# A change to a kernel

A Trainium2 kernel in Tile for eight cores. Each change is traced through the code before it is run; then its result is given, and at the end why.

## The inputs

From the reference program:

~~~python
kernel_name = 'mk_conv_preact_d1_conv_nchw64_r2_faa51e'
_drawn_inputs = setup_float32
def setup_float32(seed: int=0):
    np.random.seed(seed)
    _w = jnp.asarray
    def _rec_inputs():
        import jax
        import jax.numpy as jnp
        _gk = jax.random.key(0)
        x = 7.22e-05 + 1 * jax.random.normal(jax.random.fold_in(_gk, 1), (32, 32, 32, 32), jnp.float32)
        return x
    x = _rec_inputs()
    def _L0_conv_setup():
        import jax, jax.numpy as jnp
        import numpy as np
        PS = 8
        E = 8
        def patchify(x, ps):
            B, C, h, w = x.shape
            nv, nh = (h // ps, w // ps)
            xp = jnp.pad(x, ((0, 0), (0, 0), (1, 1), (1, 1)))
            k = ps + 2
            iv = jnp.arange(nv)[:, None] * ps + jnp.arange(k)[None, :]
            ih = jnp.arange(nh)[:, None] * ps + jnp.arange(k)[None, :]
            win = xp[:, :, iv[:, None, :, None], ih[None, :, None, :]]
            return win.reshape(B * nv * nh, C, k, k)
        def unpatchify(y, h, w, ps):
            y = y[:, :, 1:-1, 1:-1]
            nv, nh = (h // ps, w // ps)
            C = y.shape[1]
            p = y.reshape(-1, C, nv * nh, ps * ps)
            B = p.shape[0]
            p = p.transpose(0, 1, 3, 2)
            p = p.reshape(B, C, ps, ps, nv, nh)
            p = p.transpose(0, 1, 4, 2, 5, 3)
            return p.reshape(B, C, h, w)
        key = jax.random.key(0)
        k1, k2, k3 = jax.random.split(key, 3)
        C = 32
        x = jax.random.normal(k1, (32, C, 32, 32), dtype=jnp.float32)
        Wg = jax.random.normal(k2, (C, E), dtype=jnp.float32) * 0.05
        bg = jnp.zeros((E,), dtype=jnp.float32)
        Wexp = jax.random.normal(k3, (E, C, C, 3, 3), dtype=jnp.float32) * 0.05
        bexp = jnp.zeros((E, C), dtype=jnp.float32)
        return {'x': x, 'Wg': Wg, 'bg': bg, 'Wexp': Wexp, 'bexp': bexp}
    _L0_conv_all = _L0_conv_setup()
    _L0_conv_in = {k: v for k, v in _L0_conv_all.items() if k in ('Wg', 'bg', 'Wexp', 'bexp')}
    del _L0_conv_all
    return {'x': x, 'L0_conv_Wg': _L0_conv_in['Wg'], 'L0_conv_bg': _L0_conv_in['bg'], 'L0_conv_Wexp': _L0_conv_in['Wexp'], 'L0_conv_bexp': _L0_conv_in['bexp']}
def setup_float32(seed=0):
    import zlib
    import numpy as np
    out = dict(_drawn_inputs(seed))
    spreads = {'L0_conv_bg': (0.0, 0.1), 'L0_conv_bexp': (0.0, 0.8)}
    factors = {}
    for name, (base, spread) in spreads.items():
        noise = np.random.default_rng([zlib.crc32(name.encode()), seed]).standard_normal(out[name].shape)
        drawn = base * np.exp(spread * noise) if base else spread * noise
        out[name] = jnp.asarray(drawn.astype(out[name].dtype))
    for name, factor in factors.items():
        out[name] = (out[name] * factor).astype(out[name].dtype)
    return out
def setup_inputs():
    return {k: jnp.asarray(v).astype(jnp.bfloat16) for k, v in setup_float32(0).items()}
~~~

## The kernel

This version passes the check below.

~~~python
import numpy as np
import ml_dtypes
import concourse.tile as tile
import concourse.bass as bass
from concourse import mybir
from concourse.libnrt import (
    PhysicalAddress,
    get_dma_mask_from_physical,
    logical_to_physical_core_id,
)
BF = mybir.dt.bfloat16
F32 = mybir.dt.float32
A = mybir.AluOpType
AF = mybir.ActivationFunctionType
AX = mybir.AxisListType
def input_shard_spec():
    return {"x": (("core_a", "core_b", "hbm"), None, None, None)}
def _consts():
    eye = np.eye(128, dtype=np.float32)
    c8 = np.zeros((128, 8), np.float32)
    ind = np.zeros((128, 8, 5, 5), np.float32)
    seln = np.zeros((128, 2, 100), np.float32)
    dmask = np.zeros((128, 2, 25), np.float32)
    cnt = np.zeros((128, 5, 5), np.float32)
    for p in range(128):
        c8[p, p % 8] = 1.0
        for k in range(8):
            h, w = (128 * k + p) // 32, (128 * k + p) % 32
            for nv in range(5):
                for nh in range(5):
                    if 8 * nv - 1 <= h <= 8 * nv + 8 and 8 * nh - 1 <= w <= 8 * nh + 8:
                        ind[p, k, nv, nh] = 1.0
        b, c0 = p // 32, p % 32
        for n0 in range(25):
            m = 25 * c0 + n0
            dn = m // 32 - (25 * c0) // 32
            dmask[p, dn, n0] = 0.01
            seln[p, dn, 4 * (m // 32) + b] = 1.0
    cnt[:] = ind.sum(axis=(0, 1))[None]
    tie = np.tile(np.arange(8, 0, -1, dtype=np.float32), (128, 1))
    cb = np.concatenate([eye, c8, ind.reshape(128, 200)], axis=1)
    cf = np.concatenate(
        [seln.reshape(128, 200), cnt.reshape(128, 25), dmask.reshape(128, 50), tie], axis=1
    )
    return cb.astype(ml_dtypes.bfloat16), cf.astype(np.float32)
def kernel(tc, ins, outs):
    nc = tc.nc
    x, wexp, bexp = ins["x"], ins["L0_conv_Wexp"], ins["L0_conv_bexp"]
    wg, bg = ins["L0_conv_Wg"], ins["L0_conv_bg"]
    out = outs[0]
    cb_np, cf_np = _consts()
    cbd = nc.inline_tensor(cb_np, name="cbd")
    cfd = nc.inline_tensor(cf_np, name="cfd")
    V, S, G, T = nc.vector, nc.scalar, nc.gpsimd, nc.tensor
    D = nc.dram_tensor("win_scratch", [800, 400], BF)
    D2 = nc.dram_tensor("wg_scratch", [3200, 8], BF)
    E = mybir.EngineType
    with (
        tc.sbuf_pool(name="sb", bufs=1) as sb,
        tc.psum_pool(name="pc", bufs=8) as pc,
        tc.manual_schedule(engines={E.PE, E.Activation, E.DVE, E.Pool, E.SP}),
    ):
        def bank():
            return pc.tile([128, 512], F32, name="ps")
        xt = sb.tile([128, 1024], BF, name="xt")
        cb = sb.tile([128, 336], BF, name="cb")
        cf = sb.tile([128, 283], F32, name="cf")
        wt = sb.tile([128, 576], BF, name="wt")
        wgs = sb.tile([128, 25, 8], BF, name="wgs")
        bgr = sb.tile([100, 8], BF, name="bgr")
        bm = sb.tile([64, 32], BF, name="bm")
        xw = sb.tile([128, 5, 5, 10, 10], BF, name="xw")
        wv = wexp.rearrange("e co ci kh kw -> (e co ci kh kw)").rearrange(
            "(ec r f) -> r ec f", r=2, f=576
        )
        eps = sb.tile([128, 1], F32, name="eps")
        V.memset(eps[:], 1e-5)
        for k in range(2):
            nc.sync.dma_start(
                out=xt[:, 512 * k:512 * k + 512],
                in_=x.rearrange("b c h w -> (b c) (h w)")[:, 512 * k:512 * k + 512],
            )
        nc.sync.dma_start(out=cb[:], in_=cbd[:, :])
        nc.sync.dma_start(
            out=D2[:, :].rearrange("(n c) e -> n (c e)", n=100),
            in_=wg[:, :].rearrange("c e -> (c e)").unsqueeze(0).to_broadcast([100, 256]),
        )
        nc.sync.dma_start(out=cf[:], in_=cfd[:, :])
        G.memset(bm[:], 0.0)
        G.memset(xw[:].rearrange("p v h r c -> p (v h r c)"), 0.0)
        for r in range(2):
            nc.sync.dma_start(out=wt[64 * r:64 * r + 64, :], in_=wv[r])
        nc.sync.dma_start(out=wgs[:], in_=D2[:, :].rearrange("(p n) e -> p n e", n=25))
        nc.gpsimd.dma_start(out=bgr[:], in_=bg[:].unsqueeze(0).to_broadcast([100, 8]))
        nc.gpsimd.dma_start(out=bm[0:64:8, :], in_=bexp[:, :])
        xr = sb.tile([128, 2, 2, 256], BF, name="xr")
        xrv = x.rearrange("(h l) (k c) (v i) w -> k l (c v) h (i w)", l=2, k=2, v=4)
        for k in range(2):
            for l in range(2):
                nc.gpsimd.dma_start(out=xr[64 * l:64 * l + 64, k], in_=xrv[k, l])
        eye = cb[:, 0:128]
        c8 = cb[:, 128:136]
        ind = cb[:, 136:336].rearrange("p (k n) -> p k n", k=8)
        seln = cf[:, 0:200].rearrange("p (d n) -> p d n", d=2)
        cnt = cf[:, 200:225]
        dmask = cf[:, 225:275].rearrange("p (d n) -> p d n", d=2)
        tie = cf[0:100, 275:283]
        warm = sb.tile([128, 2], F32, name="warm")
        S.activation(warm[:, 0:1], eps[:], AF.Sqrt)
        xT = sb.tile([128, 8, 128], BF, name="xT")
        st = sb.tile([128, 2, 6], F32, name="st")
        mv = sb.tile([128, 2], F32, name="mv")
        sd = sb.tile([128, 1], F32, name="sd")
        rs = sb.tile([128, 1], F32, name="rs")
        nmr = sb.tile([128, 1], F32, name="nmr")
        q = sb.tile([128, 25], F32, name="q")
        xps = []
        for k2 in range(2):
            ps = bank()
            xps.append(ps)
            for k in range(4):
                kk = 4 * k2 + k
                T.matmul(
                    ps[:, 128 * k:128 * k + 128], xt[:, 128 * kk:128 * kk + 128], eye,
                    start=(k == 0), stop=(k == 3), skip_group_check=True,
                )
        for k in range(2):
            V.bn_stats(out=st[:, k, :], in_=xt[:, 512 * k:512 * k + 512])
        V.bn_aggr(out=mv[:], in_=st[:])
        def xt_evac(k2):
            S.activation(
                xT[:, 4 * k2:4 * k2 + 4, :],
                xps[k2][:].rearrange("p (k m) -> p k m", k=4),
                AF.Copy,
            )
        S.activation(sd[:], mv[:, 1:2], AF.Sqrt, bias=eps[:])
        xt_evac(0)
        V.reciprocal(rs[:], sd[:])
        V.tensor_scalar(
            out=nmr[:], in0=mv[:, 0:1], scalar1=rs[:], scalar2=-1.0, op0=A.mult, op1=A.mult
        )
        xv = xt[:].rearrange("p (v r h j) -> p v h r j", v=4, r=8, h=4)
        def norm(eng, o_, i_):
            eng.tensor_scalar(
                out=o_, in0=i_, scalar1=mv[:, 0:1], scalar2=rs[:], op0=A.subtract, op1=A.mult
            )
        G_halo = (xw[:, 0:4, 0:3, 1:9, 9], xv[:, :, 1:4, :, 0])
        norm(G, *G_halo)
        for nv in range(3):
            norm(V, xw[:, nv, 0:4, 1:9, 1:9], xv[:, nv])
        S.activation(xw[:, 3, 0:4, 1:9, 1:9], xv[:, 3], AF.Identity, bias=nmr[:], scale=rs[:])
        xt_evac(1)
        Fp = bank()
        for k in range(8):
            T.matmul(Fp[:, 0:25], xT[:, k, :], ind[:, k, :], start=(k == 0), stop=(k == 7))
        norm(V, xw[:, 0:4, 1:5, 1:9, 0], xv[:, :, :, :, 7])
        V.tensor_copy(xw[:, 1:5, :, 0, :], xw[:, 0:4, :, 8, :])
        S.activation(xw[:, 0:3, :, 9, :], xw[:, 1:4, :, 1, :], AF.Copy)
        V.tensor_scalar(out=q[:], in0=cnt, scalar1=mv[:, 0:1], scalar2=None, op0=A.mult)
        S.activation(warm[:, 1:2], sd[:], AF.Exp)
        Z = sb.tile([96, 25, 4, 10, 10], BF, name="Z")
        Dw = D[:, :].rearrange("(c n) (b f) -> b c n f", n=25, b=4)
        Dr = D[:, :].rearrange("(n c) f -> c n f", c=32)
        for k, (c0, c1) in enumerate(((0, 17), (17, 32))):
            for b in range(4):
                eng = nc.sync
                eng.dma_start(
                    out=Dw[b, c0:c1],
                    in_=xw[32 * b + c0:32 * b + c1].rearrange("p v h r c -> p (v h) (r c)"),
                )
        for n0, n1 in ((0, 13), (13, 25)):
            for kh in range(3):
                nc.sync.dma_start(
                    out=Z[32 * kh:32 * kh + 32, n0:n1].rearrange("p n b r c -> p n (b r c)")[
                        :, :, 0:380
                    ],
                    in_=Dr[:, n0:n1, 10 * kh:10 * kh + 380],
                )
        Fc = sb.tile([128, 25], F32, name="Fc")
        V.tensor_tensor(out=Fc[:], in0=Fp[:, 0:25], in1=q[:], op=A.subtract)
        Fm = sb.tile([128, 2, 25], F32, name="Fm")
        V.scalar_tensor_tensor(
            out=Fm[:], in0=Fc[:].unsqueeze(1).to_broadcast([128, 2, 25]), scalar=rs[:],
            in1=dmask, op0=A.mult, op1=A.mult,
        )
        pr1 = sb.tile([128, 2, 8, 25], F32, name="pr1")
        V.tensor_tensor(
            out=pr1[:],
            in0=Fm[:].unsqueeze(2).to_broadcast([128, 2, 8, 25]),
            in1=wgs[:].rearrange("p n e -> p e n").unsqueeze(1).to_broadcast([128, 2, 8, 25]),
            op=A.mult,
        )
        pr2 = sb.tile([128, 2, 8], F32, name="pr2")
        V.tensor_reduce(out=pr2[:], in_=pr1[:], axis=AX.X, op=A.add)
        lgp = bank()
        for d in range(2):
            T.matmul(
                lgp[0:100, 0:8], seln[:, d, :], pr2[:, d, :], start=(d == 0), stop=(d == 1)
            )
        lg = sb.tile([100, 8], F32, name="lg")
        V.tensor_tensor(out=lg[:], in0=lgp[0:100, 0:8], in1=bgr[:], op=A.add)
        mx = sb.tile([100, 1], F32, name="mx")
        V.tensor_reduce(out=mx[:], in_=lg[:], axis=AX.X, op=A.max)
        nmx = sb.tile([100, 1], F32, name="nmx")
        S.activation(nmx[:], mx[:], AF.Copy, scale=-1.0)
        ex = sb.tile([100, 8], F32, name="ex")
        sm = sb.tile([100, 1], F32, name="sm")
        S.activation(ex[:], lg[:], AF.Exp, bias=nmx[:], accum_out=sm[:])
        eq = sb.tile([100, 8], F32, name="eq")
        V.scalar_tensor_tensor(
            out=eq[:], in0=lg[:], scalar=mx[:], in1=tie, op0=A.is_ge, op1=A.mult
        )
        m2 = sb.tile([100, 1], F32, name="m2")
        V.tensor_reduce(out=m2[:], in_=eq[:], axis=AX.X, op=A.max)
        pr = sb.tile([100, 1], F32, name="pr")
        V.reciprocal(pr[:], sm[:])
        ohr = sb.tile([100, 2, 8, 8], BF, name="ohr")
        V.tensor_scalar(
            out=ohr[:],
            in0=eq[:].unsqueeze(1).unsqueeze(3).to_broadcast([100, 2, 8, 8]),
            scalar1=m2[:], scalar2=None, op0=A.is_equal,
        )
        dg = sb.tile([100, 100], BF, name="dg")
        S.activation(dg[:], eye[0:100, 0:100], AF.Copy, scale=pr[:])
        ohp = bank()
        T.matmul(ohp[:, 0:100], ohr[:].rearrange("p r e c -> p (r e c)"), dg[:])
        oh = sb.tile([128, 100], BF, name="oh")
        S.activation(oh[:], ohp[:, 0:100], AF.Copy)
        PR = ((0, 52), (52, 100))
        BD = []
        for k, (p0, p1_) in enumerate(PR):
            t = sb.tile([128, 8, p1_ - p0], BF, name=f"BD{k}")
            BD.append(t)
        def block_diag(k):
            p0, p1_ = PR[k]
            n_ = p1_ - p0
            V.tensor_tensor(
                out=BD[k][:],
                in0=ohp[:, p0:p1_].unsqueeze(1).to_broadcast([128, 8, n_]),
                in1=c8.unsqueeze(2).to_broadcast([128, 8, n_]),
                op=A.mult,
            )
        WS = [
            sb.tile([96, 3, 32, p1_ - p0], BF, name=f"WS{k}") for k, (p0, p1_) in enumerate(PR)
        ]
        Y = sb.tile([128, 2, 832], BF, name="Y")
        YT = sb.tile([128, 2, 2, 256], BF, name="YT")
        recv = sb.tile([128, 2, 2, 8, 256], BF, name="recv")
        alt = [0]
        def select(k, kw):
            np_ = PR[k][1] - PR[k][0]
            for qq in range(2):
                pss = [bank() for _ in range(2)]
                for kh in range(3):
                    for r in range(2):
                        o = qq * 288 + kh * 3 + kw
                        T.matmul(
                            pss[r][32 * kh:32 * kh + 32, 0:8 * np_],
                            wt[64 * r:64 * r + 64, o:o + 280:9],
                            BD[k][64 * r:64 * r + 64, :, :],
                            start=True, stop=True, skip_group_check=True,
                            tile_position=(64 * r, 32 * kh),
                        )
                for r in range(2):
                    src = pss[r][0:96, 0:8 * np_].rearrange("p (c n) -> p c n", c=8)
                    dst = WS[k][:, kw, :, :].rearrange("p (c s) n -> p s c n", s=4)[
                        :, 2 * r + qq
                    ]
                    if alt[0] % 9 in (0, 2, 4, 6, 8):
                        S.activation(dst, src, AF.Copy)
                    else:
                        V.tensor_copy(dst, src)
                    alt[0] += 1
        def slots(k):
            base = 13 * k
            ls = [
                [(base + 4 * g + j, b, j) for j in range(4)] for g in range(3) for b in range(4)
            ]
            if k == 0:
                ls.append([(12, b, b) for b in range(4)])
            return ls
        Bs = sb.tile([128, 25], F32, name="Bs")
        def bias():
            Bp = bank()
            for k in range(2):
                for j in range(4):
                    T.matmul(
                        Bp[32 * j:32 * j + 32, 13 * k:13 * k + 12],
                        bm[:],
                        oh[0:64, 52 * k:52 * k + 48].rearrange(
                            "p (g j b) -> p j g b", g=3, j=4
                        )[:, j],
                        start=True, stop=True, skip_group_check=True,
                    )
            for j in range(4):
                T.matmul(
                    Bp[32 * j:32 * j + 32, 12:13], bm[:], oh[0:64, 48 + j:49 + j],
                    start=True, stop=True, skip_group_check=True,
                )
            V.tensor_copy(Bs[:], Bp[:, 0:25])
        yps = {}
        def conv(k, g):
            sl = slots(k)[4 * g:4 * g + 4]
            if g % 2 == 0:
                yps[k, g // 2] = bank()
            yp = yps[k, g // 2]
            o = 256 * (g % 2)
            w = 64 * len(sl)
            for i, ps_ in enumerate(sl):
                for kw in range(3):
                    for n, b, lane in ps_:
                        T.matmul(
                            yp[32 * lane:32 * lane + 32, o + 64 * i:o + 64 * i + 64],
                            WS[k][:, kw, :, 4 * n + b - PR[k][0]],
                            Z[:, n, b, 0:8, kw:kw + 8],
                            start=(kw == 0), stop=(kw == 2), skip_group_check=True,
                            tile_position=(0, 32 * lane),
                        )
            s0 = 13 * k + 4 * g
            if len(sl) == 1:
                S.activation(
                    Y[:, k, 768:832], yp[:, o:o + 64], AF.Identity, bias=Bs[:, s0:s0 + 1]
                )
                return
            V.tensor_tensor(
                out=Y[:, k, 256 * g:256 * g + w].rearrange("p (g f) -> p g f", f=64),
                in0=yp[:, o:o + w].rearrange("p (g f) -> p g f", f=64),
                in1=Bs[:, s0:s0 + len(sl)].unsqueeze(2).to_broadcast([128, len(sl), 64]),
                op=A.add,
            )
        tps = {}
        def turn_12(k):
            for b in range(4):
                o, bl = 64 * (b // 2), b % 2
                l = 32 * b
                c = 384 if k == 0 else 0
                T.matmul(
                    tps[k][bl][o:o + 64, c:c + 16], Y[l:l + 32, 0, 768:832],
                    eye[l:l + 32, l + 16 * k:l + 16 * k + 16],
                    start=True, stop=True, skip_group_check=True,
                    tile_position=(l, o),
                )
        def turn(k, g):
            if g == 0:
                tps[k] = [bank(), bank()]
            for b in range(4):
                o, bl = 64 * (b // 2), b % 2
                c = 128 * g + 16 * k
                T.matmul(
                    tps[k][bl][o:o + 64, c:c + 128],
                    Y[:, k, 64 * (4 * g + b):64 * (4 * g + b) + 64],
                    eye,
                    start=True, stop=True, skip_group_check=True,
                )
        def turn_out(k):
            turn_12(k)
            for bl in range(2):
                dst = YT[:, k, bl, :].rearrange("p (c v n) -> p c v n", c=16, v=4)
                src = tps[k][bl][:, 0:400].rearrange("p (c v n) -> p c v n", c=16, v=5)[
                    :, :, 0:4, 0:4
                ]
                if bl == 0:
                    S.activation(dst, src, AF.Relu)
                else:
                    V.tensor_scalar(out=dst, in0=src, scalar1=0.0, scalar2=None, op0=A.max)
        fps = {}
        def resid(k):
            fp = fps[k] = bank()
            T.matmul(
                fp[:], eye, xr[:, k].rearrange("p h f -> p (h f)"),
                start=True, stop=False, skip_group_check=True,
            )
        def fin(k):
            fp = fps[k]
            for nh in range(4):
                for bl in range(2):
                    T.matmul(
                        fp[64 * bl:64 * bl + 64, :].rearrange(
                            "p (b i m j) -> p m b i j", b=2, i=8, m=4
                        )[:, nh],
                        YT[:, k, bl, nh::4],
                        eye,
                        start=False, stop=(nh == 3), skip_group_check=True,
                    )
            V.tensor_copy(recv[:, k, 0, 0, :], fp[:, 0:256])
            S.activation(recv[:, k, 1, 0, :], fp[:, 256:512], AF.Copy)
        with tc.collective(
            replica_groups=[list(range(8))], shared_outs=[recv[:]], sems=4
        ) as cc:
            block_diag(0)
            block_diag(1)
            for kw in range(3):
                select(0, kw)
            bias()
            for kw in range(3):
                select(1, kw)
            resid(0)
            for g in range(4):
                conv(0, g)
            for g in range(3):
                turn(0, g)
            turn_out(0)
            conv(1, 0)
            fin(0)
            resid(1)
            conv(1, 1)
            conv(1, 2)
            for g in range(3):
                turn(1, g)
            turn_out(1)
            fin(1)
            for arm in tc.SwitchCoreId([E.Pool], n=512):
                r = arm.logical % 8
                base = arm.logical - r
                if r == 0:
                    cc.wait_entry_barrier(synchronizes=[])
                    continue
                tgt = logical_to_physical_core_id(base, arm.node_id_4 & 1, trn_type="TRN2")
                mask = get_dma_mask_from_physical(arm.pa.phys, tgt)
                pa = PhysicalAddress.from_phys(tgt)
                for k in range(2):
                    for bh in range(2):
                        cc.remote_dma(
                            recv[:, k, bh, r, :], recv[:, k, bh, 0, :],
                            remote_sem=cc.sems[2 * k + bh],
                            pid=pa.pnc, routing_id=pa.rid, dma_engine_mask=mask,
                        )
            ov = out.rearrange(
                "(r h l) (k c) (v i) w -> k h l (c v) r (i w)", r=8, h=2, l=2, k=2, v=4
            )
            for arm in tc.SwitchCoreId([E.Pool, E.SP, E.Activation], n=512):
                if arm.logical % 8 != 0:
                    continue
                for k in range(2):
                    for bh in range(2):
                        cc.wait_inc(
                            cc.sems[2 * k + bh], 16 * 3 + 8 * 4, acquire=[recv[:, k, bh]]
                        )
                        for l in range(2):
                            (nc.sync, nc.scalar)[l].dma_start(
                                out=ov[k, bh, l], in_=recv[64 * l:64 * l + 64, k, bh, :, :]
                            )
~~~

## The check

Each version is built for the chip and then run in the instruction-level simulator with its race detector on. The run must end, and the outputs must be finite and agree with the reference within bounds. A version can fail by a data race, a semaphore race, a deadlock, NaN or inf, wrong values, a read of memory that it has not written, or a refusal by the build. The simulator fills memory that was never written with NaN and refuses most reads of bytes that still belong to an earlier tile. Tile gives a tile its slot at its first write; tiles of one tag take their slots in the order in which the code first writes them, while other ready work may be reordered; a deadlock over slots is found when the kernel is built.

## Change 1, to the kernel above

~~~diff
--- before.py
+++ after.py
@@ -35,23 +35,39 @@
             m = 25 * c0 + n0
             dn = m // 32 - (25 * c0) // 32
             dmask[p, dn, n0] = 0.01
-            seln[p, dn, 4 * (m // 32) + b] = 1.0
+            n = m // 32
+            seln[p, dn, b * 13 + n if n < 13 else 52 + b * 12 + n - 13] = 1.0
     cnt[:] = ind.sum(axis=(0, 1))[None]
     tie = np.tile(np.arange(8, 0, -1, dtype=np.float32), (128, 1))
     cb = np.concatenate([eye, c8, ind.reshape(128, 200)], axis=1)
     cf = np.concatenate(
         [seln.reshape(128, 200), cnt.reshape(128, 25), dmask.reshape(128, 50), tie], axis=1
     )
-    return cb.astype(ml_dtypes.bfloat16), cf.astype(np.float32)
+    sel = np.zeros((128, 2, 4, 4, 64), np.float32)
+    for k in range(2):
+        for g in range(4):
+            for p in range(128):
+                if g == 3:
+                    if p // 32 != 1:
+                        continue
+                    m = 384 + p % 32 - 400 * k
+                else:
+                    m = 32 * (13 * k + 4 * g) + p - 400 * k
+                if 0 <= m < 400 and m % 5 < 4 and m % 25 < 20:
+                    sel[p, k, g, m % 5, 4 * (m // 25) + m % 25 // 5] = 1.0
+    bf = ml_dtypes.bfloat16
+    return cb.astype(bf), cf.astype(np.float32), sel.reshape(128, 2048).astype(bf)
 def kernel(tc, ins, outs):
     nc = tc.nc
     x, wexp, bexp = ins["x"], ins["L0_conv_Wexp"], ins["L0_conv_bexp"]
     wg, bg = ins["L0_conv_Wg"], ins["L0_conv_bg"]
     out = outs[0]
-    cb_np, cf_np = _consts()
+    cb_np, cf_np, sel_np = _consts()
     cbd = nc.inline_tensor(cb_np, name="cbd")
+    seld = nc.inline_tensor(sel_np, name="seld")
     cfd = nc.inline_tensor(cf_np, name="cfd")
     V, S, G, T = nc.vector, nc.scalar, nc.gpsimd, nc.tensor
+    ond = nc.inline_tensor(np.ones((1, 10000), ml_dtypes.bfloat16), name="ond")
     D = nc.dram_tensor("win_scratch", [800, 400], BF)
     D2 = nc.dram_tensor("wg_scratch", [3200, 8], BF)
     E = mybir.EngineType
@@ -65,39 +81,49 @@
         xt = sb.tile([128, 1024], BF, name="xt")
         cb = sb.tile([128, 336], BF, name="cb")
         cf = sb.tile([128, 283], F32, name="cf")
-        wt = sb.tile([128, 576], BF, name="wt")
+        wt = sb.tile([128, 578], BF, name="wt")
         wgs = sb.tile([128, 25, 8], BF, name="wgs")
-        bgr = sb.tile([100, 8], BF, name="bgr")
-        bm = sb.tile([64, 32], BF, name="bm")
+        bgr = sb.tile([1, 8], BF, name="bgr")
+        on1 = sb.tile([1, 100], BF, name="on1")
         xw = sb.tile([128, 5, 5, 10, 10], BF, name="xw")
+        sel = sb.tile([128, 2, 4, 4, 64], BF, name="sel")
+        Y = sb.tile([128, 7, 256], BF, name="Y")
+        xr = sb.tile([128, 2, 2, 256], BF, name="xr")
+        Z = sb.tile([97, 25, 4, 10, 10], BF, name="Z")
+        warm = sb.tile([128, 2], F32, name="warm")
         wv = wexp.rearrange("e co ci kh kw -> (e co ci kh kw)").rearrange(
             "(ec r f) -> r ec f", r=2, f=576
         )
-        eps = sb.tile([128, 1], F32, name="eps")
-        V.memset(eps[:], 1e-5)
+        bv = bexp.rearrange("e co -> (e co)").rearrange("(ec r q) -> r ec q", r=2, q=2)
+        xrv = x.rearrange("(h l) (k c) (v i) w -> k l (c v) h (i w)", l=2, k=2, v=4)
+        V.memset(warm[:], 0.0)
+        V.memset(on1[:], 1.0)
+        S.activation(warm[:, 1:2], warm[:, 0:1], AF.Exp)
+        nc.gpsimd.dma_start(
+            out=D2[:, :].rearrange("(n c) e -> n (c e)", n=100),
+            in_=wg[:, :].rearrange("c e -> (c e)").unsqueeze(0).to_broadcast([100, 256]),
+        )
         for k in range(2):
             nc.sync.dma_start(
                 out=xt[:, 512 * k:512 * k + 512],
                 in_=x.rearrange("b c h w -> (b c) (h w)")[:, 512 * k:512 * k + 512],
             )
         nc.sync.dma_start(out=cb[:], in_=cbd[:, :])
-        nc.sync.dma_start(
-            out=D2[:, :].rearrange("(n c) e -> n (c e)", n=100),
-            in_=wg[:, :].rearrange("c e -> (c e)").unsqueeze(0).to_broadcast([100, 256]),
-        )
         nc.sync.dma_start(out=cf[:], in_=cfd[:, :])
-        G.memset(bm[:], 0.0)
+        nc.sync.dma_start(out=wgs[:], in_=D2[:, :].rearrange("(p n) e -> p n e", n=25))
+        for r in range(2):
+            nc.sync.dma_start(out=wt[64 * r:64 * r + 64, 0:576], in_=wv[r])
+        for r in range(2):
+            nc.sync.dma_start(out=wt[64 * r:64 * r + 64, 576:578], in_=bv[r])
+        nc.sync.dma_start(out=sel[:].rearrange("p k g h m -> p (k g h m)"), in_=seld[:, :])
+        V.memset(Y[:, 6, :], 0.0)
         G.memset(xw[:].rearrange("p v h r c -> p (v h r c)"), 0.0)
-        for r in range(2):
-            nc.sync.dma_start(out=wt[64 * r:64 * r + 64, :], in_=wv[r])
-        nc.sync.dma_start(out=wgs[:], in_=D2[:, :].rearrange("(p n) e -> p n e", n=25))
-        nc.gpsimd.dma_start(out=bgr[:], in_=bg[:].unsqueeze(0).to_broadcast([100, 8]))
-        nc.gpsimd.dma_start(out=bm[0:64:8, :], in_=bexp[:, :])
-        xr = sb.tile([128, 2, 2, 256], BF, name="xr")
-        xrv = x.rearrange("(h l) (k c) (v i) w -> k l (c v) h (i w)", l=2, k=2, v=4)
-        for k in range(2):
-            for l in range(2):
-                nc.gpsimd.dma_start(out=xr[64 * l:64 * l + 64, k], in_=xrv[k, l])
+        nc.gpsimd.dma_start(out=bgr[:], in_=bg[:].unsqueeze(0))
+        nc.gpsimd.dma_start(
+            out=Z[96:97].rearrange("p n b r c -> p (n b r c)"), in_=ond[:, :]
+        )
+        for l in range(2):
+            nc.gpsimd.dma_start(out=xr[64 * l:64 * l + 64, 0], in_=xrv[0, l])
         eye = cb[:, 0:128]
         c8 = cb[:, 128:136]
         ind = cb[:, 136:336].rearrange("p (k n) -> p k n", k=8)
@@ -105,15 +131,14 @@
         cnt = cf[:, 200:225]
         dmask = cf[:, 225:275].rearrange("p (d n) -> p d n", d=2)
         tie = cf[0:100, 275:283]
-        warm = sb.tile([128, 2], F32, name="warm")
-        S.activation(warm[:, 0:1], eps[:], AF.Sqrt)
         xT = sb.tile([128, 8, 128], BF, name="xT")
         st = sb.tile([128, 2, 6], F32, name="st")
         mv = sb.tile([128, 2], F32, name="mv")
-        sd = sb.tile([128, 1], F32, name="sd")
         rs = sb.tile([128, 1], F32, name="rs")
         nmr = sb.tile([128, 1], F32, name="nmr")
-        q = sb.tile([128, 25], F32, name="q")
+        nm = sb.tile([128, 1], F32, name="nm")
+        Fc = sb.tile([128, 25], F32, name="Fc")
+        wm = sb.tile([128, 2, 8, 25], F32, name="wm")
         xps = []
         for k2 in range(2):
             ps = bank()
@@ -133,12 +158,14 @@
                 xps[k2][:].rearrange("p (k m) -> p k m", k=4),
                 AF.Copy,
             )
-        S.activation(sd[:], mv[:, 1:2], AF.Sqrt, bias=eps[:])
+        G.tensor_scalar(
+            out=rs[:], in0=mv[:, 1:2], scalar1=1e-5, scalar2=-0.5, op0=A.add, op1=A.pow
+        )
         xt_evac(0)
-        V.reciprocal(rs[:], sd[:])
         V.tensor_scalar(
             out=nmr[:], in0=mv[:, 0:1], scalar1=rs[:], scalar2=-1.0, op0=A.mult, op1=A.mult
         )
+        V.tensor_scalar(out=nm[:], in0=mv[:, 0:1], scalar1=-1.0, scalar2=None, op0=A.mult)
         xv = xt[:].rearrange("p (v r h j) -> p v h r j", v=4, r=8, h=4)
         def norm(eng, o_, i_):
             eng.tensor_scalar(
@@ -156,9 +183,17 @@
         norm(V, xw[:, 0:4, 1:5, 1:9, 0], xv[:, :, :, :, 7])
         V.tensor_copy(xw[:, 1:5, :, 0, :], xw[:, 0:4, :, 8, :])
         S.activation(xw[:, 0:3, :, 9, :], xw[:, 1:4, :, 1, :], AF.Copy)
-        V.tensor_scalar(out=q[:], in0=cnt, scalar1=mv[:, 0:1], scalar2=None, op0=A.mult)
-        S.activation(warm[:, 1:2], sd[:], AF.Exp)
-        Z = sb.tile([96, 25, 4, 10, 10], BF, name="Z")
+        G.tensor_tensor(
+            out=wm[:],
+            in0=dmask.unsqueeze(2).to_broadcast([128, 2, 8, 25]),
+            in1=wgs[:].rearrange("p n e -> p e n").unsqueeze(1).to_broadcast([128, 2, 8, 25]),
+            op=A.mult,
+        )
+        V.scalar_tensor_tensor(
+            out=Fc[:], in0=cnt, scalar=nm[:], in1=Fp[:, 0:25], op0=A.mult, op1=A.add
+        )
+        for l in range(2):
+            nc.gpsimd.dma_start(out=xr[64 * l:64 * l + 64, 1], in_=xrv[1, l])
         Dw = D[:, :].rearrange("(c n) (b f) -> b c n f", n=25, b=4)
         Dr = D[:, :].rearrange("(n c) f -> c n f", c=32)
         for k, (c0, c1) in enumerate(((0, 17), (17, 32))):
@@ -176,56 +211,46 @@
                     ],
                     in_=Dr[:, n0:n1, 10 * kh:10 * kh + 380],
                 )
-        Fc = sb.tile([128, 25], F32, name="Fc")
-        V.tensor_tensor(out=Fc[:], in0=Fp[:, 0:25], in1=q[:], op=A.subtract)
-        Fm = sb.tile([128, 2, 25], F32, name="Fm")
+        pr1 = sb.tile([128, 2, 8, 25], F32, name="pr1")
         V.scalar_tensor_tensor(
-            out=Fm[:], in0=Fc[:].unsqueeze(1).to_broadcast([128, 2, 25]), scalar=rs[:],
-            in1=dmask, op0=A.mult, op1=A.mult,
-        )
-        pr1 = sb.tile([128, 2, 8, 25], F32, name="pr1")
-        V.tensor_tensor(
-            out=pr1[:],
-            in0=Fm[:].unsqueeze(2).to_broadcast([128, 2, 8, 25]),
-            in1=wgs[:].rearrange("p n e -> p e n").unsqueeze(1).to_broadcast([128, 2, 8, 25]),
-            op=A.mult,
+            out=pr1[:].rearrange("p d e n -> p (d e) n"),
+            in0=Fc[:].unsqueeze(1).to_broadcast([128, 16, 25]),
+            scalar=rs[:], in1=wm[:].rearrange("p d e n -> p (d e) n"),
+            op0=A.mult, op1=A.mult,
         )
         pr2 = sb.tile([128, 2, 8], F32, name="pr2")
         V.tensor_reduce(out=pr2[:], in_=pr1[:], axis=AX.X, op=A.add)
         lgp = bank()
+        lg = lgp[0:100, 0:8]
+        T.matmul(lg, on1[:], bgr[:], start=True, stop=False)
         for d in range(2):
-            T.matmul(
-                lgp[0:100, 0:8], seln[:, d, :], pr2[:, d, :], start=(d == 0), stop=(d == 1)
-            )
-        lg = sb.tile([100, 8], F32, name="lg")
-        V.tensor_tensor(out=lg[:], in0=lgp[0:100, 0:8], in1=bgr[:], op=A.add)
-        mx = sb.tile([100, 1], F32, name="mx")
-        V.tensor_reduce(out=mx[:], in_=lg[:], axis=AX.X, op=A.max)
+            T.matmul(lg, seln[:, d, :], pr2[:, d, :], start=False, stop=(d == 1))
         nmx = sb.tile([100, 1], F32, name="nmx")
-        S.activation(nmx[:], mx[:], AF.Copy, scale=-1.0)
+        V.tensor_reduce(out=nmx[:], in_=lg, axis=AX.X, op=A.max, negate=True)
         ex = sb.tile([100, 8], F32, name="ex")
         sm = sb.tile([100, 1], F32, name="sm")
-        S.activation(ex[:], lg[:], AF.Exp, bias=nmx[:], accum_out=sm[:])
+        S.activation(ex[:], lg, AF.Exp, bias=nmx[:], accum_out=sm[:])
         eq = sb.tile([100, 8], F32, name="eq")
-        V.scalar_tensor_tensor(
-            out=eq[:], in0=lg[:], scalar=mx[:], in1=tie, op0=A.is_ge, op1=A.mult
-        )
+        V.tensor_scalar(
+            out=eq[:], in0=lg, scalar1=-1.0, scalar2=nmx[:], op0=A.mult, op1=A.is_le
+        )
+        V.tensor_tensor(out=eq[:], in0=eq[:], in1=tie, op=A.mult)
         m2 = sb.tile([100, 1], F32, name="m2")
         V.tensor_reduce(out=m2[:], in_=eq[:], axis=AX.X, op=A.max)
-        pr = sb.tile([100, 1], F32, name="pr")
-        V.reciprocal(pr[:], sm[:])
         ohr = sb.tile([100, 2, 8, 8], BF, name="ohr")
         V.tensor_scalar(
             out=ohr[:],
             in0=eq[:].unsqueeze(1).unsqueeze(3).to_broadcast([100, 2, 8, 8]),
             scalar1=m2[:], scalar2=None, op0=A.is_equal,
         )
+        pr = sb.tile([100, 1], F32, name="pr")
+        V.reciprocal(pr[:], sm[:])
         dg = sb.tile([100, 100], BF, name="dg")
-        S.activation(dg[:], eye[0:100, 0:100], AF.Copy, scale=pr[:])
+        V.tensor_scalar(
+            out=dg[:], in0=eye[0:100, 0:100], scalar1=pr[:], scalar2=None, op0=A.mult
+        )
         ohp = bank()
         T.matmul(ohp[:, 0:100], ohr[:].rearrange("p r e c -> p (r e c)"), dg[:])
-        oh = sb.tile([128, 100], BF, name="oh")
-        S.activation(oh[:], ohp[:, 0:100], AF.Copy)
         PR = ((0, 52), (52, 100))
         BD = []
         for k, (p0, p1_) in enumerate(PR):
@@ -241,29 +266,30 @@
                 op=A.mult,
             )
         WS = [
-            sb.tile([96, 3, 32, p1_ - p0], BF, name=f"WS{k}") for k, (p0, p1_) in enumerate(PR)
+            sb.tile([97, 3, p1_ - p0, 32], BF, name=f"WS{k}") for k, (p0, p1_) in enumerate(PR)
         ]
-        Y = sb.tile([128, 2, 832], BF, name="Y")
-        YT = sb.tile([128, 2, 2, 256], BF, name="YT")
         recv = sb.tile([128, 2, 2, 8, 256], BF, name="recv")
         alt = [0]
         def select(k, kw):
             np_ = PR[k][1] - PR[k][0]
+            rows = 97 if kw == 1 else 96
             for qq in range(2):
                 pss = [bank() for _ in range(2)]
-                for kh in range(3):
+                for kh in range(3 if kw != 1 else 4):
                     for r in range(2):
                         o = qq * 288 + kh * 3 + kw
                         T.matmul(
-                            pss[r][32 * kh:32 * kh + 32, 0:8 * np_],
-                            wt[64 * r:64 * r + 64, o:o + 280:9],
+                            pss[r][32 * kh:min(32 * kh + 32, 97), 0:8 * np_],
+                            wt[64 * r:64 * r + 64, o:o + 280:9]
+                            if kh < 3
+                            else wt[64 * r:64 * r + 64, 576 + qq:577 + qq],
                             BD[k][64 * r:64 * r + 64, :, :],
                             start=True, stop=True, skip_group_check=True,
                             tile_position=(64 * r, 32 * kh),
                         )
                 for r in range(2):
-                    src = pss[r][0:96, 0:8 * np_].rearrange("p (c n) -> p c n", c=8)
-                    dst = WS[k][:, kw, :, :].rearrange("p (c s) n -> p s c n", s=4)[
+                    src = pss[r][0:rows, 0:8 * np_].rearrange("p (c n) -> p c n", c=8)
+                    dst = WS[k][0:rows, kw, :, :].rearrange("p n (c s) -> p s c n", s=4)[
                         :, 2 * r + qq
                     ]
                     if alt[0] % 9 in (0, 2, 4, 6, 8):
@@ -271,98 +297,46 @@
                     else:
                         V.tensor_copy(dst, src)
                     alt[0] += 1
-        def slots(k):
-            base = 13 * k
-            ls = [
-                [(base + 4 * g + j, b, j) for j in range(4)] for g in range(3) for b in range(4)
-            ]
-            if k == 0:
-                ls.append([(12, b, b) for b in range(4)])
-            return ls
-        Bs = sb.tile([128, 25], F32, name="Bs")
-        def bias():
-            Bp = bank()
-            for k in range(2):
-                for j in range(4):
-                    T.matmul(
-                        Bp[32 * j:32 * j + 32, 13 * k:13 * k + 12],
-                        bm[:],
-                        oh[0:64, 52 * k:52 * k + 48].rearrange(
-                            "p (g j b) -> p j g b", g=3, j=4
-                        )[:, j],
-                        start=True, stop=True, skip_group_check=True,
-                    )
-            for j in range(4):
-                T.matmul(
-                    Bp[32 * j:32 * j + 32, 12:13], bm[:], oh[0:64, 48 + j:49 + j],
-                    start=True, stop=True, skip_group_check=True,
-                )
-            V.tensor_copy(Bs[:], Bp[:, 0:25])
-        yps = {}
         def conv(k, g):
-            sl = slots(k)[4 * g:4 * g + 4]
-            if g % 2 == 0:
-                yps[k, g // 2] = bank()
-            yp = yps[k, g // 2]
-            o = 256 * (g % 2)
-            w = 64 * len(sl)
-            for i, ps_ in enumerate(sl):
+            yp = bank()
+            nn = 13 - k
+            for b in range(4):
                 for kw in range(3):
-                    for n, b, lane in ps_:
+                    rows = 97 if kw == 1 else 96
+                    for t in range(2):
+                        n = 4 * g + 2 * t
+                        i = nn * b + n
                         T.matmul(
-                            yp[32 * lane:32 * lane + 32, o + 64 * i:o + 64 * i + 64],
-                            WS[k][:, kw, :, 4 * n + b - PR[k][0]],
-                            Z[:, n, b, 0:8, kw:kw + 8],
+                            yp[64 * t:64 * t + 64, 128 * b:128 * b + 128],
+                            WS[k][0:rows, kw, i:i + 2, :].rearrange("p n c -> p (n c)"),
+                            Z[0:rows, 13 * k + n:13 * k + n + 2, b, 0:8, kw:kw + 8],
                             start=(kw == 0), stop=(kw == 2), skip_group_check=True,
-                            tile_position=(0, 32 * lane),
+                            tile_position=(0, 64 * t),
                         )
-            s0 = 13 * k + 4 * g
-            if len(sl) == 1:
-                S.activation(
-                    Y[:, k, 768:832], yp[:, o:o + 64], AF.Identity, bias=Bs[:, s0:s0 + 1]
-                )
-                return
-            V.tensor_tensor(
-                out=Y[:, k, 256 * g:256 * g + w].rearrange("p (g f) -> p g f", f=64),
-                in0=yp[:, o:o + w].rearrange("p (g f) -> p g f", f=64),
-                in1=Bs[:, s0:s0 + len(sl)].unsqueeze(2).to_broadcast([128, len(sl), 64]),
-                op=A.add,
-            )
-        tps = {}
-        def turn_12(k):
-            for b in range(4):
-                o, bl = 64 * (b // 2), b % 2
-                l = 32 * b
-                c = 384 if k == 0 else 0
-                T.matmul(
-                    tps[k][bl][o:o + 64, c:c + 16], Y[l:l + 32, 0, 768:832],
-                    eye[l:l + 32, l + 16 * k:l + 16 * k + 16],
-                    start=True, stop=True, skip_group_check=True,
-                    tile_position=(l, o),
-                )
-        def turn(k, g):
-            if g == 0:
-                tps[k] = [bank(), bank()]
-            for b in range(4):
-                o, bl = 64 * (b // 2), b % 2
-                c = 128 * g + 16 * k
-                T.matmul(
-                    tps[k][bl][o:o + 64, c:c + 128],
-                    Y[:, k, 64 * (4 * g + b):64 * (4 * g + b) + 64],
-                    eye,
-                    start=True, stop=True, skip_group_check=True,
-                )
-        def turn_out(k):
-            turn_12(k)
-            for bl in range(2):
-                dst = YT[:, k, bl, :].rearrange("p (c v n) -> p c v n", c=16, v=4)
-                src = tps[k][bl][:, 0:400].rearrange("p (c v n) -> p c v n", c=16, v=5)[
-                    :, :, 0:4, 0:4
+            for q in range(4):
+                src = yp[32 * q:32 * q + 32, :].rearrange("p (b n f) -> p n b f", b=4, n=2)[
+                    :, q % 2
                 ]
-                if bl == 0:
+                dst = Y[32 * q:32 * q + 32, 3 * k + g, :].rearrange("p (b f) -> p b f", b=4)
+                if q % 2 == 0:
                     S.activation(dst, src, AF.Relu)
                 else:
                     V.tensor_scalar(out=dst, in0=src, scalar1=0.0, scalar2=None, op0=A.max)
+        def conv12():
+            yp = bank()
+            for b in range(4):
+                for kw in range(3):
+                    rows = 97 if kw == 1 else 96
+                    T.matmul(
+                        yp[0:64, 64 * b:64 * b + 64],
+                        WS[0][0:rows, kw, 13 * b + 11:13 * b + 13, :].rearrange(
+                            "p n c -> p (n c)"
+                        ),
+                        Z[0:rows, 12, b, 0:8, kw:kw + 8],
+                        start=(kw == 0), stop=(kw == 2), skip_group_check=True,
+                        tile_position=(0, 0),
+                    )
+            S.activation(Y[32:64, 6, :], yp[32:64, 0:256], AF.Relu)
         fps = {}
         def resid(k):
             fp = fps[k] = bank()
@@ -370,18 +344,22 @@
                 fp[:], eye, xr[:, k].rearrange("p h f -> p (h f)"),
                 start=True, stop=False, skip_group_check=True,
             )
-        def fin(k):
+        def fin(k, g):
             fp = fps[k]
+            yv = Y[:, 6 if g == 3 else 3 * k + g, :].rearrange("p (h l f) -> p l h f", h=2, l=2)
             for nh in range(4):
-                for bl in range(2):
+                for l in range(2):
                     T.matmul(
-                        fp[64 * bl:64 * bl + 64, :].rearrange(
+                        fp[64 * l:64 * l + 64, :].rearrange(
                             "p (b i m j) -> p m b i j", b=2, i=8, m=4
                         )[:, nh],
-                        YT[:, k, bl, nh::4],
-                        eye,
-                        start=False, stop=(nh == 3), skip_group_check=True,
+                        sel[:, k, g, nh, :],
+                        yv[:, l],
+                        start=False, stop=True, skip_group_check=True,
+                        tile_position=(0, 64 * l),
                     )
+        def ship(k):
+            fp = fps[k]
             V.tensor_copy(recv[:, k, 0, 0, :], fp[:, 0:256])
             S.activation(recv[:, k, 1, 0, :], fp[:, 256:512], AF.Copy)
         with tc.collective(
@@ -389,26 +367,28 @@
         ) as cc:
             block_diag(0)
             block_diag(1)
-            for kw in range(3):
-                select(0, kw)
-            bias()
-            for kw in range(3):
-                select(1, kw)
+            for k in range(2):
+                for kw in range(3):
+                    select(k, kw)
+            conv(0, 0)
             resid(0)
-            for g in range(4):
-                conv(0, g)
-            for g in range(3):
-                turn(0, g)
-            turn_out(0)
+            conv(0, 1)
+            fin(0, 0)
+            conv(0, 2)
+            fin(0, 1)
+            conv12()
+            fin(0, 2)
+            fin(0, 3)
+            ship(0)
+            resid(1)
+            fin(1, 3)
             conv(1, 0)
-            fin(0)
-            resid(1)
             conv(1, 1)
+            fin(1, 0)
             conv(1, 2)
-            for g in range(3):
-                turn(1, g)
-            turn_out(1)
-            fin(1)
+            fin(1, 1)
+            fin(1, 2)
+            ship(1)
             for arm in tc.SwitchCoreId([E.Pool], n=512):
                 r = arm.logical % 8
                 base = arm.logical - r
@@ -428,7 +408,7 @@
             ov = out.rearrange(
                 "(r h l) (k c) (v i) w -> k h l (c v) r (i w)", r=8, h=2, l=2, k=2, v=4
             )
-            for arm in tc.SwitchCoreId([E.Pool, E.SP, E.Activation], n=512):
+            for arm in tc.SwitchCoreId([E.Pool, E.SP], n=512):
                 if arm.logical % 8 != 0:
                     continue
                 for k in range(2):
@@ -437,6 +417,6 @@
                             cc.sems[2 * k + bh], 16 * 3 + 8 * 4, acquire=[recv[:, k, bh]]
                         )
                         for l in range(2):
-                            (nc.sync, nc.scalar)[l].dma_start(
+                            nc.sync.dma_start(
                                 out=ov[k, bh, l], in_=recv[64 * l:64 * l + 64, k, bh, :, :]
                             )
~~~

### Trace

1. Hunks in order.
   - `_consts`: `seln` columns are reordered batch-major; `sel` is new.
   - Setup: `wt` widens to 578; `bgr` becomes one row and `on1` is new; `Z` gets row 96; `Y` is [128,7,256]; the `D2` write moves to the Pool queue; `bm` and `eps` go.
   - Statistics: `rs` comes from Pool pow; `nm` and `wm` are added.
   - Gating: the bias enters by matmul and `lg` stays in PSUM.
   - `select`: a fourth `kh` writes bank row 96; `WS` becomes [97,3,n,32].
   - `conv`: patches in pairs; `conv12` is new; `turn`, `bias` and `slots` go.
   - `fin` uses `sel`; `ship` is split off; the order is rewritten; output DMAs go on SP only.

2. Does the new `seln` column match its readers? `n = m // 32` runs 0..24 (m at most 799). n=0,b=0 gives 0; n=12,b=3 gives 51; n=13,b=0 gives 52; n=24,b=3 gives 52+36+11=99. `PR` cuts at 52, so within k=0 the index is 13b+n and within k=1 it is 12b+n-13. `i = nn * b + n` with `nn = 13 - k` is the same index. `conv12` takes 13b+11:13b+13, whose second column is n=12. All agree.

3. `D2` is written from Pool's queue and read from SP's. Queue order gives nothing, and the Trainium skill's DMA page says that even one queue would not order them; the completion semaphore does. Tile makes that wait from the access history of `D2`, as it must for `Dw` to `Dr`. SP waits at `wgs` for a Pool DMA that is issued first on Pool and needs nothing, so no cycle arises.

4. Is each setup byte written before it is read? `wt[..., 0:576]` and `576:578` come from two DMA pairs. `bv` splits (e co) as (ec r q), the split of `wv`: ec = 8e+c and co = 4c+2r+q, matching `dst` index `2 * r + qq`. The last strided weight is 288+8+279=575. `Z[96:97]` takes 25·4·100=10000 elements, equal to `ond`. Rows 0..95 of `Z` hold 380 of 400 elements per patch; the highest read is 300+70+9=379. `warm` and `on1` are set by memset.

5. Statistics. `rs` = (var+1e-5)^-0.5 on Pool, from SBUF to SBUF, so the ban on Pool touching PSUM is not met. The Trainium skill does not say which ALU operations Pool takes; pow there is a residual risk. `norm(G, ...)` and `V` read `rs` afterwards under Tile's waits. The removed names `sd`, `q` and `eps` have lost their readers: as a variable, `q` is now only a loop variable in `conv`.

6. Gating algebra. `Fc` = cnt·(-mean)+Fp, where only Fp is in PSUM, so the limit of one PSUM tensor input holds. `wm` = dmask·wgs over [128,2,8,25]; `pr1` views it as [128,16,25] and multiplies by Fc and rs, giving the old product in another order. The Pool operands of `wm` are all SBUF, written by `cf` and `wgs` DMAs.

7. Logits in PSUM. `T.matmul(lg, on1[:], bgr[:], start=True, stop=False)` writes [100,8] by K=1, then two fp32 matmuls add with `start=False` to the same columns. The bits are set by the first, so both accumulate. Different operand dtypes meet only as fp32 sums in PSUM. `negate=True` gives -max; `lg*-1 <= nmx` holds exactly at the maximum, as negation is exact. `tie` then picks the first, as before. ACT and DVE both read this bank; Tile serializes same-bank pairs of engines.

8. r=0 and r=1 are different row tiles of one tiling mode, which must not write the same bank and quadrant without a wait or an explicit drain between them, and they write `pss[0]` and `pss[1]`. Width is 8·52=416 or 384, under 512. The evacuation reads 97 rows only for kw=1; for kw=0 and 2 it reads 96. `conv` uses 97 rows only at kw=1 too, so `WS` row 96 is never read unwritten. The bias is added once, scaled by the gate probability through `BD`, as `oh` scaled it.

9. `conv` trips. k=0,g=0,b=0,t=0: weights i=0,1, patches 0,1, output yp[0:64, 0:128]. k=0,g=1,b=2,t=1: n=6, i=32, yp[64:128, 256:384]. k=1,g=2,b=3,t=1: n=10, i=46:48 of 48, patches 23,24 of 25. Does a `start` at kw=0 destroy an open sum? t=0 clears quadrants 0,1 and t=1 quadrants 2,3; within one b the kw chain ends before the next b clears bits, and clearing leaves data. The two column tiles use disjoint partitions. Products with mismatched patch and weight are dropped by `[:, q % 2]`: row block q holds patch 4g+q, wanted column half q%2. Reads start at 32q, legal quadrants, and bytes of `Y` written by ACT and DVE are disjoint.

10. `conv12` writes yp[0:64, 0:256]; only rows 32:64 (n=12) reach `Y[32:64, 6]`. Other rows of `Y[:, 6]` are zero by `V.memset(Y[:, 6, :], 0.0)`, so zero weights never meet NaN.

11. Does `sel` put values where the removed transposes did? Row p of slot g is flat m=32(13k+4g)+p-400k, that is 128g+p for k=0 and 128g+16+p for k=1, equal to the old `c = 128 * g + 16 * k`. For g=3, k=0 gives 384..399 from channels 0..15, and k=1 gives 0..15 from 16..31. Column 4·(m//25)+(m%25)//5 and nh=m%5 equal the old (c v n) order. `(h l f)` splits b=2h+l, matching the old `b // 2` and `b % 2`.

12. `fin` adds into a bank that `resid` wrote whole with `start=True`; later `start=False` matmuls find every bit set. `stop=True` in the middle changes nothing on hardware, and the group check is skipped. `l` selects column tiles 0 and 64, each spanning all rows, so no row-tile conflict. `fin(1, 3)` comes after `resid(1)` and `conv12`.

13. Slots of tag `ps`: `resid(0)` is followed by conv(0,1), conv(0,2), conv12, then `ship(0)` frees it before `resid(1)`. After `resid(1)` only three more banks are taken. Eight slots suffice even in strict rotation. Select banks are freed by evacuations issued in the same order.

14. The tail: `ship` copies both halves; Pool's remote DMAs follow. The output arm drops Activation because both stores are now `nc.sync.dma_start`, after `wait_inc` with unchanged count 16·3+8·4=80 and `acquire`. No ACT instruction stays in that arm.

15. Weighing: no fault was followed to failure. The riskiest new access is `WS` and `Z` row 96 read by K=97 matmuls; `rows = 97 if kw == 1 else 96` on both sides closes it. What remains is builder acceptance of pow on Pool and the mixed-dtype group. The forecast is a pass.

Verdict before the run: it passes the check (chance of passing: 82 in 100).

### Result

The version was refused by the build.

~~~text
AssertionError: tensor_scalar on nc.gpsimd: op0=add and op1=pow must each be one of bypass, add, subtract, mult, max, min, is_equal, is_gt, is_ge, is_le, is_lt, the Pool engine's TENSOR_SCALAR op set (neuron-cc: NCC_IXCG966 "Instruction engine check failed (Pool)"; a bit-vector op pair is a Vector-engine-only form there, NCC_IBIR766). not_equal and the bit-vector ops run on nc.vector.tensor_scalar; divide, pow, mod and abs_max on neither engine's tensor_scalar
~~~

## Trying a fix

The build refuses `G.tensor_scalar(... scalar1=1e-5, scalar2=-0.5, op0=A.add, op1=A.pow)`, the new line that computes `rs`. `add` is in the Pool set that the message lists, but `pow` is not, and the message also says that `pow` runs on neither engine's tensor_scalar. Step 5 named this only as a residual risk. Moving the line to `V` would therefore be refused too. The other Pool tensor_scalar, `norm(G, ...)`, uses subtract and mult, both listed. A repair has to supply (var + 1e-5)^-0.5 in `rs` by other instructions, before `nmr` and every norm. The form of the kernel that passed does this: a Sqrt activation with an epsilon bias tile, then `V.reciprocal`. The change removed `eps` and `sd`, so both must return.

~~~diff
--- before.py
+++ after.py
@@ -135,4 +135,7 @@
         st = sb.tile([128, 2, 6], F32, name="st")
         mv = sb.tile([128, 2], F32, name="mv")
+        eps = sb.tile([128, 1], F32, name="eps")
+        V.memset(eps[:], 1e-5)
+        sd = sb.tile([128, 1], F32, name="sd")
         rs = sb.tile([128, 1], F32, name="rs")
         nmr = sb.tile([128, 1], F32, name="nmr")
@@ -159,8 +162,7 @@
                 AF.Copy,
             )
-        G.tensor_scalar(
-            out=rs[:], in0=mv[:, 1:2], scalar1=1e-5, scalar2=-0.5, op0=A.add, op1=A.pow
-        )
+        S.activation(sd[:], mv[:, 1:2], AF.Sqrt, bias=eps[:])
         xt_evac(0)
+        V.reciprocal(rs[:], sd[:])
         V.tensor_scalar(
             out=nmr[:], in0=mv[:, 0:1], scalar1=rs[:], scalar2=-1.0, op0=A.mult, op1=A.mult
~~~

The patch removes the only `pow`, and the Sqrt with reciprocal is the sequence that already passed, with `eps` written before it is read. Two [128,1] tiles add little space. Sqrt and Exp need different table sets, which the build loads before each use. The refusal may have hidden a later fault: the Pool multiply with mixed dtypes, `negate=True` on a PSUM input, the logits group of mixed dtype, or the K=97 products. Their traced ranges hold, so a pass is more likely than not. Chance of passing: 77 in 100.

The patched version passed the check.

The run confirms that the refusal came from the `pow` line and that the rest passes the check once that line is replaced; the patched version was not run on a chip. The patch cures the fault. It gives up computing `rs` on Pool without a square root on ScalarE. The early `AF.Exp` on `warm` stays, though Sqrt now follows it and needs another table set; no result depends on that warm-up.

## Why change 1 failed

The deciding rule comes from the message: each operation of a Pool `tensor_scalar` must belong to the engine's fixed set, whatever the shapes, memory and order are. Before the change these lines were safe because the power was split in two, with the square root as an activation on `S` and the reciprocal on `V`, so no `tensor_scalar` had to form it.

On a chip. The build refuses this version, so no program exists and nothing reaches a chip.

The trace in hindsight. Step 5 met the line and closed it too lightly. It checked that the operands are in SBUF, called pow "a residual risk", and went on. Step 15 named it again and still forecast a pass. An open question was treated as permission.

The printed code gave a warning, though not the list itself. Every Pool compute instruction of the passing kernel is a memset or a `norm` with subtract and mult, and pow appears nowhere in it. That kernel computes this value with Sqrt on `S` and a reciprocal on `V`. The Trainium skill's ScalarE page likewise builds Rsqrt from VectorE's reciprocal and a Sqrt activation, though with the reciprocal first. An operation new to the whole kernel, on an engine that had run only simple arithmetic, deserved the main weight.

Step 15 also named row 96 of `WS` and `Z` as the riskiest new access; the patched version keeps it and passes. The index ranges of step 2, the width of 416 in step 8 and the count of 80 in step 14 recount correctly.

To carry over. When a change moves arithmetic to `nc.gpsimd.tensor_scalar`, check `op0` and `op1` each against the Pool set of bypass, add, subtract, mult, max, min and the five listed comparisons. Pow is refused there, and by the message on the Vector engine's `tensor_scalar` as well.
